# A change to a kernel

A Trainium2 kernel in raw Bass. Each change is traced through the code before it is run; then its result is given, and at the end why.

## The inputs

From the reference program:

~~~python
kernel_name = 'mk_gnn_preln_d2_gnn_r16_b816f7'
~~~

The reference program's inputs, by name, type and shape:

~~~text
x: float32 [6250, 128]
src: int32 [206250]
dst: int32 [206250]
L0_gnn_W_enc: float32 [128, 128]
L0_gnn_b_enc: float32 [128]
L0_gnn_msg_W1: float32 [2, 128, 256]
L0_gnn_msg_b1: float32 [2, 128]
L0_gnn_msg_W2: float32 [2, 128, 128]
L0_gnn_msg_b2: float32 [2, 128]
L0_gnn_upd_W: float32 [2, 128, 256]
L0_gnn_upd_b: float32 [2, 128]
L0_gnn_ln_g: float32 [2, 128]
L0_gnn_ln_b: float32 [2, 128]
L0_gnn_W_out: float32 [128, 128]
L0_gnn_b_out: float32 [128]
L1_gnn_Wl: float32 [3, 128, 128]
L1_gnn_bl: float32 [3, 128]
L1_gnn_Wr: float32 [3, 128, 128]
~~~

## The kernel

This version passes the check below. Parts that the changes do not touch are left out, as marked.

~~~python
from contextlib import ExitStack
import concourse.bass as bass
from concourse import mybir
F32 = mybir.dt.float32
BF16 = mybir.dt.bfloat16
F16 = mybir.dt.float16
I32 = mybir.dt.int32
F32R = mybir.dt.float32r
ALU = mybir.AluOpType
ACT = mybir.ActivationFunctionType
AX = mybir.AxisListType.X
N = 6250
E = 206250
D = 128
P = 125
NT = N // P
ET = E // P
PAIRS = ET // 2
L0 = 2
L1 = 3
EPS = 1e-5
PARTS = 3
ROW = PARTS * D
CP = 2
CROW = CP * D
TOP = 14
LP = 2
STACKED = 96
W = D + 1
CELL = 128
GROUP = 4
PAIRED = NT // 2
BODY = 2 * NT // GROUP
# ... lines 34 to 39 stand in the diff
UNIT_RING = 4
UNITS = 2 * NT // UNIT
WIDE = 112
SAMPLE = 33
RG = 4
RK = 10
COLS = RG * RK
BOTH = 2 * COLS
SORTS = NT // 2
FORE = RK // 2
WIN = 128 * RK
GW = 32
KS = (NT + 3) // 4
HALVES = [list(range(0, 6)), list(range(6, KS))]
SPARE = KS - 1
SPARE_J = 3
FULL = NT // 4
VISIT = [len(ks) for ks in HALVES]
SLOT = [0, 1, 2, 0, 1, 2, 3]
SPAN = [3, 4]
CELL_RING = 4
LEAD = 8
PAY = 30
KW = 14
TURNED = 2 * KS * RG
FOLD = NT // 4 * 2
MAGIC = 1.5 * 2.0 ** 23
assert ET % SAMPLE == 0 and BODY % RING == 0 and 4 * FULL + 2 == NT and KS == FULL + 1
assert NT * P == N and ET * P == E and NT % 2 == 0 and ET % 2 == 0
ENC, MSG, UPD_H, UPD_M, OUT, LIN_L, LIN_R = 0, 1, 5, 7, 9, 10, 13
NW = 16
CONSTANTS = 31
B_1, B_UPD, B_OUT, B_LIN = 0, 2, 4, 5
NB = 8
C_B2, C_G, C_B, C_ENC = 0, L0, 2 * L0, 3 * L0
NC = 3 * L0 + 1
LOADS = NW + L0 + NC + NB
PB = 5
TB = 10
NB_LOOPS = NT // TB
assert NB_LOOPS * TB == NT and TB % 2 == 0 and TB % PB == 0
DUOS = NT // 2
PER = TB // 2
TURN, MULT, SPLIT, LOW, TABLE = PER + 1, PER + 2, PER + 3, PER + 4, 2 * PER + 3
class Steps:
    def __init__(self, eng, sem):
        self.eng, self.sem, self.base, self.k, self.i, self.per = eng, sem, 0, 0, None, 0
    def now(self):
        return self.base + self.k if self.i is None else self.i * self.per + (self.base + self.k)
    def did(self, ins):
        ins.then_inc(self.sem, 1)
        self.k += 1
        return self.now()
    def after(self, value):
        self.eng.wait_ge(self.sem, value)
    def last(self):
        self.after(self.now())
    def enter(self, i, per):
        self.base, self.k, self.i, self.per = self.base + self.k, 0, i, per
    def leave(self, times):
        assert self.k == self.per, (self.k, self.per)
        self.base, self.k, self.i = self.base + times * self.per, 0, None
def build(nc, x, src, dst, W_enc, b_enc, msg_W1, msg_b1, msg_W2, msg_b2, upd_W, upd_b, ln_g, ln_b,
          W_out, b_out, Wl, bl, Wr, out):
    with ExitStack() as ctx:
# ... lines 105 to 111 left out
        cells_dram = nc.dram_tensor("cells_kept", [PAIRED, 128, 2 * NT * 126], F16, kind="Internal").ap()
# ... lines 113 to 145 left out
        before = sb("before", [P, P])
# ... lines 147 to 189 left out
        arena = sb("arena", [128, arena_words])
# ... lines 191 to 194 left out
        cells_r = cellr[0:P, :].rearrange("p (r c e) -> p r c e", r=UNIT_RING, c=UNIT)
        def carver(memory, words):
            at = [0]
            def carve(shape, dt=F32):
                n = 1
                for k in shape[1:]:
                    n *= k
                size = (n + 1) // 2 if dt in (BF16, F16) else n
                a = memory[0:shape[0], at[0]:at[0] + size]
                at[0] += size
                assert at[0] <= words, (at[0], words)
                if dt != F32:
                    a = a.bitcast(dt)[:, 0:n]
                dims = " ".join(f"d{k}" for k in range(1, len(shape)))
                return a.rearrange(f"p ({dims}) -> p {dims}", **{f"d{k}": shape[k] for k in range(1, len(shape))})
            return carve
        carve = carver(tabf[:, 0:(NW + L0) * D], (NW + L0) * D)
        squares = carve([128, 2 * L0 + 1, D])
        bias2 = carve([1, 2 * L0, D])
        bounds = carve([128, L0 + 1, D])
        bound, linear_bound = bounds[:, 0:L0], bounds[:, L0]
        raised = carve([128, L0, D])
        lifted = carve([128, L0, D])
        power = carve([128, L0, D])
        inverse = raised
        scalei = lifted.bitcast(I32)
        carve = carver(arena, STAGE_WORDS)
        hT = carve([128, 2, 2, 128])
        carve = carver(arena, STAGE_WORDS)
        aT = carve([128, 2, 2, 128])
        spread = carve([P, 3, 2, D])
        raws = carve([P, 3, 2, 2, D])
        selfm = carve([P, 3, 2, D])
        carve = carver(arena, arena_words)
        srci = carve([P, ET], I32)
        dsti = carve([P, ET], I32)
        sidx = carve([P, 2], I32)
        didx = carve([P, 2], I32)
        widx = carve([P, 2], I32)
        dcol = carve([P, 2])
        drep = carve([P, 2, P])
        same = carve([P, 2, P])
        earlier = carve([P, 2, P])
        nearl = carve([P, 2])
        wsel = carve([P, 2, 2])
        rows = carve([P, 2, 2, CP, D], F16)
        part = carve([P, 2, 2, D])
        msum = carve([P, 2, W])
        msg = carve([P, 2, W])
        carve = carver(arena, arena_words)
        toN = [carve([P, n * RG * CELL], F16) for n in SPAN]
        toB = [carve([STACKED, n * RG * CELL], F16) for n in SPAN]
        toE = [carve([128, n, RG, GW]) for n in SPAN]
        cur = carve([STACKED, 2, RG, D], F16)
        ovrows = carve([128, CP, D], F16)
        carve = carver(arena[:, STAGE_WORDS:], arena_words - STAGE_WORDS)
        slist = [[None, None], [None, None]]
        for n in range(2):
            slist[0][n] = carve([128, 2, 4 * RG * CELL], F16)
        msgs = carve([128, CELL_RING, RG, W + 1])
        carve = carver(tabf[:, NT * 2 * D:2 * half], 2 * half - NT * 2 * D)
        stack_in = [carve([CP * GW, RG, D], F16) for _ in range(2)]
# ... lines 257 to 263 stand in the diff
        carve = carver(Hf, NT * D)
        one_cell = carve([128, 2, COLS, NT], BF16)
        payload = carve([128, BOTH, PAY], BF16)
        one_slot1 = carve([128, COLS, CELL], BF16)
        carve = carver(AGGf, NT * W)
        one_slot0 = carve([128, COLS, CELL], BF16)
        ranks_bf = carve([128, 2, RG, RK * NT], BF16)
        prod = carve([128, COLS, NT], BF16)
        extra4 = carve([128, NT, RG, 2])
        one_slot = [one_slot0, one_slot1]
        carve = carver(tabf[:, (NW + L0) * D:half], half - (NW + L0) * D)
        from_slots = carve([128, RG, NT, KS], BF16)
        ovint = carve([128, RG, NT], I32)
        carve = carver(Hf, NT * D)
        dstl = carve([P, ET], I32)
        samp = carve([P, NT])
        carve = carver(AGGf, NT * W)
        less = carve([P, NT, RG * (NT + 2)], BF16)
        carve = carver(arena, arena_words)
        win = carve([128, 2, BOTH], I32)
        node = carve([128, 2, BOTH])
        s_of = carve([128, 2, BOTH])
        scale = carve([128, 2, BOTH])
        local = carve([128, BOTH])
        loops = carve([128, BOTH])
        inside = carve([128, 2, BOTH])
        group0 = carve([128, BOTH])
        group1 = carve([128, BOTH])
        off2 = carve([128, 2, BOTH, 2], BF16)
        to2 = carve([128, 2, BOTH, 2], BF16)
        q1 = carve([128, BOTH, 2], BF16)
        rank = carve([128, BOTH])
        selfe = carve([128, 2, BOTH])
        others = carve([128, 2, BOTH])
        selfto = carve([128, 2, BOTH])
        quot = carve([128, 2, 3, BOTH])
        first = carve([128, 2, 3, BOTH])
        keep = carve([128, BOTH])
        code = carve([128, BOTH])
        code2 = carve([128, BOTH, 2], BF16)
        one_k = carve([128, BOTH, KW], BF16)
        placing = carve([128, BOTH])
        slot0 = carve([128, BOTH])
        over = carve([128, BOTH], BF16)
        otot = carve([128, 2 * RG], BF16)
        oslot = carve([128, BOTH])
        slot1 = carve([128, BOTH, 2], BF16)
        rtot = carve([128, 2, RG, NT], BF16)
        Sb = carve([128, 2, 2, KS, RG], BF16)
        filled = carve([128, RG, NT * KS])
        ovf = carve([128, RG, NT])
        b2rep = carve([D, L0 + 1, P])
        counti = carve([128, 128], I32)
        rowi = carve([128, 1], I32)
        tilei = carve([128, 2, NT + 2], I32)
        junki = carve([P, 1], I32)
        STb = carve([TURNED, 2, 2, CELL], F16)
        starts_at = carve([128, RG, NT + 2])
        xn = carve([P, 2, D])
        psum = ctx.enter_context(nc.psum_tensor("psum", [128, 8, 512], F32))
        bank = [psum[:, k, :] for k in range(8)]
        psRank = psum[:, 0:RG, 0:RK * NT]
        psTot, psSlot, psTurn, psCount = bank[4], bank[5], bank[6], bank[7]
        psMsg, psA = [bank[1]] + bank[4:8], bank[2:4]
# ... lines 328 to 444 left out
        l_from = sem("linear_onehots_ready")
        l_C = sem("linear_counts_ready")
        l_Cc = sem("linear_counts_copied")
        l_sum = sem("linear_rows_summed")
        l_add = sem("linear_part_added")
        l_agg = sem("linear_aggregate_copied")
        l_keep = [sem(f"linear_counts_stored{b}") for b in range(RING)]
# ... lines 452 to 461 left out
        def hold(eng, name, s, value):
            eng.wait_ge(s, value)
            eng.sem_inc(gate[name], 1)
# ... lines 465 to 499 left out
        def pairs(a):
            return a.rearrange("p c (n e) -> p c n e", e=2)
        def columns(numbers, width, count):
            a = numbers[:, 0:width].rearrange("p (o n e) -> p o n e", o=1, e=2)
            return a.to_broadcast([128, count, width // 2, 2])
        def along(values, width):
            c = values.shape[1]
            return values.rearrange("p c (o e) -> p c o e", o=1).to_broadcast([128, c, width // 2, 2])
# ... lines 508 to 740 left out
        def sort_dve(dve, input_step):
# ... lines 742 to 755 left out
            def find_cells(m, v, tiles):
# ... lines 757 to 765 left out
                step.did(dve.tensor_tensor(loops, fr, to, ALU.is_equal))
# ... lines 767 to 787 left out
            def mark_cells(n, u, starting=False):
# ... lines 789 to 792 left out
                dve.tensor_tensor(pairs(one_cell[:, u]), columns(col1, NT, COLS), along(q1[:, u * COLS:(u + 1) * COLS], NT), ALU.is_equal
                                  ).then_inc(o_cell, 1)
            def pick_ranks(n, u):
                dve.wait_ge(o_rkc, n * 2 + 2)
                a = step.did(dve.tensor_tensor(pairs(prod), pairs(one_cell[:, u]),
                                               pairs(ranks_bf[:, u].rearrange("p g (k c) -> p (g k) c", c=NT)), ALU.mult))
# ... lines 799 to 804 left out
            def place(m, v, starting=False):
# ... lines 806 to 821 left out
                c = step.did(dve.tensor_tensor(pairs(one_k), columns(col1, KW, BOTH), along(code2, KW), ALU.is_equal))
# ... lines 823 to 827 left out
                step.did(dve.tensor_tensor(pairs(payload[:, :, 0:KW]), pairs(one_k), along(off2[:, v], KW), ALU.mult))
                step.did(dve.tensor_tensor(pairs(payload[:, :, KW:2 * KW]), pairs(one_k), along(to2[:, v], KW), ALU.mult))
            def pick_and_find(m, n, v, w, tiles, starting):
                def product(u):
                    return step.did(dve.tensor_tensor(pairs(prod), pairs(one_cell[:, u]),
                                                      pairs(ranks_bf[:, u].rearrange("p g (k c) -> p (g k) c", c=NT)), ALU.mult))
# ... lines 834 to 855 left out
                step.did(dve.tensor_tensor(loops, fr, to, ALU.is_equal))
# ... lines 857 to 897 left out
                c = step.did(dve.tensor_tensor(pairs(one_k), columns(col1, KW, BOTH), along(code2, KW), ALU.is_equal))
# ... lines 899 to 902 left out
                    dve.wait_ge(o_perm, m * 2)
                step.did(dve.tensor_copy(payload[:, :, 2 * KW], selfe[:, v]))
                step.did(dve.tensor_tensor(payload[:, :, 2 * KW + 1], over, s_of[:, v], ALU.mult))
                step.after(c)
                step.did(dve.tensor_tensor(pairs(payload[:, :, 0:KW]), pairs(one_k), along(off2[:, v], KW), ALU.mult))
                step.did(dve.tensor_tensor(pairs(payload[:, :, KW:2 * KW]), pairs(one_k), along(to2[:, v], KW), ALU.mult))
            def find_slots(m, starting=False):
                dve.wait_ge(o_ovr, m + 1)
                a = step.did(dve.scalar_tensor_tensor(out=oslot, in0=psOver, scalar=float(SPARE_J * GW + 1), in1=over, op0=ALU.add, op1=ALU.mult))
                step.after(a)
                a = step.did(dve.tensor_tensor(slot1, twice(slot0), twice(oslot), ALU.add))
                step.after(a)
                for u in range(2):
                    if not starting:
                        dve.wait_ge(o_perm, m * 2 + (u - 1))
                    dve.tensor_tensor(pairs(one_slot[u]), columns(col1, CELL, COLS), along(slot1[:, u * COLS:(u + 1) * COLS], CELL), ALU.is_equal
                                      ).then_inc(o_slot, 1)
            def sort_pair(m, n, v, starting, follow):
                if follow is None:
                    for u in range(2):
                        pick_ranks(n + u, u)
                    place(m, v, starting)
                else:
                    pick_and_find(m, n, v, 1 - v, follow, starting)
                    for u in range(2):
                        mark_cells(n + (u + 2), u)
                find_slots(m, starting)
            find_cells(0, 0, slice(0, 2))
            for u in range(2):
                mark_cells(u, u, True)
            dve.wait_ge(s_x, 32)
            for t in range(NT):
                input_step.did(dve.bn_stats(stats[:, t, :], X[:, t, :]))
            input_variance_dve(dve, input_step)
            sort_pair(0, 0, 0, True, slice(2, 4))
            dve.wait_ge(s_std, 1)
            a = input_step.did(dve.reciprocal(rstd[:], std[:]))
            input_step.after(a)
            dve.scalar_tensor_tensor(out=shift[:], in0=mean[:], scalar=-1.0, in1=rstd[:], op0=ALU.mult, op1=ALU.mult).then_inc(s_h, 1)
            sort_pair(1, 2, 1, False, slice(4, 6))
            with dve.Fori(0, SORTS // 2 - 1) as i:
                step.enter(i, 2 * (14 + 6 + 12 + 2))
                for k in range(2):
                    sort_pair(i * 2 + (k + 2), i * 4 + (2 * k + 4), k, False, bass.ds(i * 4 + (2 * k + 6), 2))
                step.leave(SORTS // 2 - 1)
            sort_pair(SORTS - 1, NT - 2, 0, False, None)
            dve.wait_ge(o_S, NT)
            spare = slice(SPARE_J * GW, (SPARE_J + 1) * GW)
            step.did(dve.tensor_scalar(filled, to_slots[:, :, 0:NT].rearrange("p g t k -> p g (t k)"), 0.0, None, ALU.is_gt))
            step.did(dve.tensor_reduce(selfs[:, 1:NT + 1], extra4[:, :, :, 0], AX, ALU.add))
            step.did(dve.scalar_tensor_tensor(out=ovf[spare], in0=extra4[spare, :, :, 1].rearrange("p t g -> p g t"), scalar=float(P),
                                              in1=from_slots[spare, :, :, SPARE], op0=ALU.mult, op1=ALU.add))
            step.last()
            step.did(dve.tensor_scalar(ovint[spare], ovf[spare], -1.0, 0.0, ALU.add, ALU.max))
            step.did(dve.tensor_reduce(placed[:, 1:2], selfs[:, 1:NT + 1], AX, ALU.add))
            step.last()
            dve.sem_inc(o_flag, 1)
            dve.tensor_reduce(placed[:, 0:1], filled.rearrange("p g e -> p (g e)"), AX, ALU.add).then_inc(o_flag, 1)
            dve.wait_ge(o_nless, 2)
            step.did(dve.tensor_scalar(missing[:, 0:1], psCount[0:1, 480:481], -1.0, float(E), ALU.mult, ALU.add))
            step.last()
# ... lines 964 to 969 stand in the diff
            return group_done(i, k, pos - at + last, extra)
        def cell(pos, c):
            return divmod(pos % BODY * GROUP + c, NT)
        def add_parts(i, k, u):
            return i * 2 + (k * (NT + 1) + (1 if u == 0 else 0) + 1)
        def part_sums(u, p, width):
            return psA[u][0:P, p * D:p * D + width].rearrange("p (o d) -> p o d", o=1)
        def visit_base(kk):
            return LEAD + sum(NT * VISIT[q % 2] for q in range(kk))
        def ahead(kk, lead):
            return {0: 0, 1: kk // 2, 2: 2 * kk, 3: 3 * (kk // 2)}[lead]
        def visit_done(i, kk, pos, lead=0):
            return i * VISIT[kk % 2] + (visit_base(kk) + ahead(kk, lead) + pos + 1)
        def before_visit(i, kk, pos, lead=0):
            n = VISIT[kk % 2]
            at = pos % n
            return visit_done(i, kk, pos - (n - 3 if at < 3 else 3 if at < 6 else n), lead)
        def part_of(at):
            return 0 if at < 3 else 1
        def part_end(kk, half):
            return 2 if half == 0 else VISIT[kk % 2] - 1
        def part_done(kk, tile, half):
            return LEAD + kk // 2 * (4 * NT + 1) + kk % 2 * 2 * NT + 2 * tile + half + 1
        def marks_done(kk, tile, half):
            return LEAD + kk * (2 * NT + 1) + 2 * tile + half + 1
        def positions(kk, half):
            return part_end(kk, half) - 3 * half + 1
        def tiles_before(kk, with_spare):
            return kk * NT + (kk // 2 if with_spare else 0)
        def part_sums(u, p, width):
            return psA[u][0:P, p * D:p * D + width].rearrange("p (o d) -> p o d", o=1)
        def cells_sp(sp, l):
            def lists(kk, w, half, at, free):
                sp.wait_ge(f_toN, free)
                ks = HALVES[kk % 2]
                k0, k1 = ks[3 * half], ks[part_end(kk, half)] + 1
                for a, rows in ((0, 128), (1, CP * GW)):
                    sp.dma_start(slist[w][half][0:rows, a, 0:(k1 - k0) * RG * CELL], slots_dram[at, a, k0:k1, :]
                                 .rearrange("o k e -> o (k e)").to_broadcast([rows, (k1 - k0) * RG * CELL])).then_inc(f_list[w][half], 16)
            def stack(w, at, free):
                sp.wait_ge(f_cur[1], free)
                sp.dma_start(stack_in[w].rearrange("q g d -> q (g d)"), stack_dram[at].rearrange("o p i g d -> (o p i) (g d)")).then_inc(f_stk[w], 16)
            for u in range(2):
                sp.wait_ge(o_store[u], 16 * (SORTS // 2 + 1))
            for w in range(2):
                if w and l == 0:
                    sp.wait_ge(s_h, 1 + NB_LOOPS)
                for half in range(2):
                    lists(2 * l, w, half, slice(1 + w, 2 + w), LEAD + l * (4 * NT + 1))
            for c in range(NB_LOOPS):
                sp.wait_ge(m_low, l * DUOS + (c + 1) * PER)
                for g in range(RG):
                    n = min(GW, P - g * GW)
                    sp.dma_start(stack_dram[c * TB:(c + 1) * TB, :, 0:n, g, :].rearrange("t p i d -> i (t p) d"),
                                 TABH[g * GW:g * GW + n, 1, c * TB:(c + 1) * TB].rearrange("i t p d -> i (t p) d")).then_inc(f_stack[c // 2], 16)
                if c == 2:
                    sp.wait_ge(f_stack[0], 128 * (l + 1))
                    for w in range(2):
                        stack(w, slice(w, w + 1), 1 + tiles_before(2 * l, False))
            sp.wait_ge(f_stack[1], 128 * (l + 1))
            for h in range(2):
# ... lines 1031 to 1071 left out
        def cells_pool(pool, l):
# ... lines 1073 to 1086 left out
            hold(pool, "pool", f_table, 16 * PAIRED * (l + 1))
# ... lines 1088 to 1160 left out
                        for pos in range(n):
                            act.wait_ge(f_gat, i * (2 * n) + visit_done(w, kk, pos, 2))
                            act.wait_ge(f_sca, i * (2 * n) + before_visit(w, kk, pos))
                            act.activation(msgs[:, SLOT[pos], :, 0:D], psCell[SLOT[pos]].rearrange("p (c d) -> p c d", d=D), ACT.Relu
                                           ).then_inc(f_msg, 1)
                            if pos == 0:
                                own_rows(1, w, None, i * (2 * n) + visit_done(w - 1, kk, n - 1, 2))
                            if pos == 3:
                                own_rows(0, 1 - w, i * 16 + 16 * (kk * (NT // 2) + (kk // 2 if w else 0) + 1 + w), i * (2 * n) + visit_done(w, kk, 2, 2))
        def cells_dve(dve, l):
            for h in range(2):
                kk = 2 * l + h
                n = VISIT[h]
                def by_node(i, w, tile, half):
                    v = (w + tile) % 2
                    spare = kk // 2 if (v, half) == (0, 0) else 0
                    dve.wait_ge(f_list[v][half], i * 32 + 32 * (kk * (NT // 2) + spare + (w + tile) // 2 + 1))
                    dve.wait_ge(f_gat, i * (2 * n) + visit_done(w + tile - 1, kk, part_end(kk, half), 2))
                    span = slice(0, positions(kk, half) * RG * CELL)
                    dve.tensor_scalar(toN[half][:, span], slist[v][half][0:P, 0, span], row1[0:P, :], None, ALU.is_equal)
                    dve.tensor_scalar(toB[half][0:CP * GW, span], slist[v][half][0:CP * GW, 1, span], row32[:], None, ALU.is_equal).then_inc(f_toN, 1)
                def by_slot(i, w, tile, half):
                    count = positions(kk, half)
                    grid = [128, count, RG, GW]
                    at = slice(w + tile, w + tile + 1) if isinstance(i, int) else bass.ds(i * 2 + (w + tile), 1)
                    k0 = HALVES[h][3 * half]
                    dve.wait_ge(f_sca, i * (2 * n) + visit_done(w + tile - 1, kk, part_end(kk, half)))
                    dve.tensor_tensor(toE[half][:, 0:count], col1[:, 0:GW].rearrange("p (o u e) -> p o u e", o=1, u=1).to_broadcast(grid),
                                      to_slots[:, :, at, k0:k0 + count].rearrange("p g o k -> p (o k) g").rearrange("p k (g e) -> p k g e", e=1)
                                      .to_broadcast(grid), ALU.is_equal).then_inc(f_toE, 1)
                def sums(half, at, done, before):
                    hold(dve, "dve", f_sca, done)
                    hold(dve, "dve", f_add[1 - half], before)
                    dve.tensor_tensor(AGGs[:, at, :], AGGs[:, at, :], part_sums(half, 0, W), ALU.add).then_inc(f_add[half], 1)
                if h == 0:
                    dve.wait_ge(m_self, (l + 1) * DUOS)
                    dve.wait_ge(m_low, (l + 1) * DUOS)
                    by_node(0, 0, 0, 0)
                dve.wait_ge(f_toE, LEAD + kk * (2 * NT + 1))
                by_slot(0, 0, 0, 0)
                with dve.Fori(0, NT // 2) as i:
                    for w in range(2):
                        by_node(i, w, 0, 1)
                        sums(1, bass.ds(i * 2 + w, 1), i * (2 * n) + visit_done(w - 1, kk, n - 1), i * 2 + (kk * NT + w + 1))
                        by_slot(i, w, 0, 1)
                        by_node(i, w, 1, 0)
                        sums(0, bass.ds(i * 2 + (w + 1), 1), i * (2 * n) + visit_done(w, kk, 2), i * 2 + (kk * (NT + 1) + w + 2))
                        by_slot(i, w, 1, 0)
                sums(1, slice(NT, NT + 1), visit_done(NT - 1, kk, n - 1), (kk + 1) * NT + 1)
            dve.wait_ge(f_add[1], 1 + 2 * (l + 1) * (NT + 1))
            dve.wait_ge(f_add[0], 1 + 2 * (l + 1) * NT)
            dve.sem_inc(s_agg, 1)
        def kept_chunk(i, l, c):
            return i * (UNITS // 2) + ((l - 1) * PAIRED * (UNITS // 2) + c)
        def linear_sp(sp, l):
            if l == 0:
                with sp.Fori(0, PAIRED) as i:
                    for pos in range(BODY):
                        sp.wait_ge(l_Cc, group_done(i, 0, pos))
                        sp.dma_start(cells_dram[bass.ds(i, 1), :, pos * GROUP * 126:(pos + 1) * GROUP * 126].rearrange("o p e -> (o p) e"),
                                     cells[:, pos % RING].rearrange("p c e -> p (c e)")).then_inc(l_keep[pos % RING], 16)
# ... lines 1222 to 1227 stand in the diff
                        sp.wait_ge(l_cast[e], kept_chunk(i, l, c) + 1)
                    sp.dma_start(kept[c % KEPT_BUFFERS], cells_dram[bass.ds(i, 1), :, c * KEPT * 126:(c + 1) * KEPT * 126]
                                 .rearrange("o p e -> (o p) e")).then_inc(l_load[c % KEPT_BUFFERS], 16)
            if l < L1 - 1:
                with sp.Fori(0, PAIRED) as i:
                    loads(i)
                return
            for b in range(NB_LOOPS):
                with sp.Fori(b * PER, (b + 1) * PER) as i:
                    loads(i)
                if b:
                    sp.wait_ge(p_done, (NT + 1) * l + 1 + TB * b)
                    store_result(sp, slice((b - 1) * TB, b * TB))
        def widen(eng, copy, i, l, q):
            c, e = divmod(q, 2)
            rounds = UNITS // 2 // KEPT_BUFFERS
            eng.wait_ge(l_load[c % KEPT_BUFFERS], i * (16 * rounds) + (16 * ((l - 1) * PAIRED * rounds + c // KEPT_BUFFERS + 1)))
            eng.wait_ge(l_unit, i * UNITS + ((l - 1) * PAIRED * UNITS + q + 1))
            held = kept[c % KEPT_BUFFERS][0:P, e * UNIT * 126:(e + 1) * UNIT * 126]
            copy(cells_r[:, q % UNIT_RING], held.rearrange("p (c e) -> p c e", c=UNIT)).then_inc(l_cast[e], 1)
        def linear_pool(pool, l):
            def own_slots(tile, u):
                at = u * NT
                for a in range(2):
                    pool.tensor_copy(curS2[:, at:at + 4 * FULL, a, :].rearrange("p (k j) e -> p k j e", j=RG),
                                     regroup[:, a, :, tile, 0:FULL].rearrange("p j o k -> p k j o").to_broadcast([128, FULL, RG, 2]))
                    o = pool.tensor_copy(curS2[:, at + 4 * FULL:at + NT, a, :], regroup[:, a, 0:2, tile, FULL].to_broadcast([128, 2, 2]))
                o.then_inc(l_own, 1)
            def far_rows(i, u):
                hold(pool, "pool", l_ovd[u], i + (l * PAIRED + 1))
                pool.tensor_copy(ovcur[:, u:u + 1], ovidx[:, bass.ds(i * 2 + u, 1)]).then_inc(l_ovi, 1)
                hold(pool, "pool", l_ovi, i * 2 + (l * NT + u + 1))
                pool.indirect_dma_start(ovrow[:, u, :], None, rows_dram, bass.IndirectOffsetOnAxis(ap=ovcur[:, u:u + 1], axis=0)
                                        ).then_inc(l_ovr[u], 16)
            if l == 0:
                pool.memset(cells[96:128], 0.0).then_inc(l_clear, 1)
                hold(pool, "pool", l_clear, 1)
                hold(pool, "pool", l_list, 16)
                pool.memset(regroup[:, :, :, NT, :], 0.0).then_inc(l_clear, 1)
                hold(pool, "pool", l_clear, 2)
                pool.tensor_copy(ovto[:], regroup[:, 1, SPARE_J, 0:NT, SPARE]).then_inc(l_clear, 1)
                hold(pool, "pool", s_tab, (l + 1) * NB_LOOPS)
                own_slots(slice(0, 1), 0)
            hold(pool, "pool", h_rows, 32 * NB_LOOPS * (l + 1))
            with pool.Fori(0, PAIRED) as i:
                if l:
                    for u in range(2):
# ... lines 1275 to 1292 stand in the diff
                pe.wait_ge(l_ovr[u], i * 16 + 16 * (l * PAIRED + 1))
                pe.wait_ge(l_ovo[u], i + (l * PAIRED + 1))
                pe.matmul(psA[u][0:P, 0:D], ovone[:, u, 0:P], ovrow[:, u, :], start=False, stop=False, skip_group_check=True).then_inc(l_ovd[u], 1)
            def total(i, pos):
                pe.wait_ge(l_Cc, group_done(i, 0, pos))
                for u in range(2):
                    if pos == LAST[u]:
                        far_total(i, u)
                for u in range(2):
                    if pos == FIRST[u]:
                        pe.wait_ge(l_agg, i * 2 + (l * (NT + 1) + u + 2))
                for c in range(GROUP):
                    u, t = cell(pos, c)
                    m = pe.matmul(psA[u][0:P, 0:LP * D], cells[0:P, pos % RING, c, 0:P], TABL[:, t].rearrange("p c d -> p (c d)"),
                                  start=t == 0, stop=t == NT - 1, skip_group_check=True)
                m.then_inc(l_sum, 1)
            def total_kept(i, q):
                c, e = divmod(q, 2)
                pe.wait_ge(l_cast[e], i * (UNITS // 2) + ((l - 1) * PAIRED * (UNITS // 2) + c + KEPT_BUFFERS + 1))
                u, first = divmod(q * UNIT, NT)
                if first == 0:
                    pe.wait_ge(l_agg, i * 2 + (l * (NT + 1) + u + 2))
                if first + UNIT == NT:
                    far_total(i, u)
                for k in range(UNIT):
                    m = pe.matmul(psA[u][0:P, 0:2 * D], cells_r[:, q % UNIT_RING, k, 0:P], TABR[:, first + k].rearrange("p c d -> p (c d)"),
                                  start=first + k == 0, stop=first + k == NT - 1, skip_group_check=True)
                m.then_inc(l_unit, 1)
            if l:
                pe.wait_ge(s_tab, (l + 1) * NB_LOOPS)
                with pe.Fori(0, PAIRED) as i:
                    for q in range(UNITS):
                        total_kept(i, q)
                return
            for pos in range(2):
                count(0, pos)
            with pe.Fori(0, PAIRED) as i:
                for pos in range(BODY):
                    count(i, pos + 2)
                    total(i, pos)
        def linear_act(act, l):
            if l:
                with act.Fori(0, PAIRED) as i:
                    for q in range(0, UNITS, 2):
                        widen(act, act.copy, i, l, q)
                return
            act.wait_ge(l_clear, 2)
            with act.Fori(0, PAIRED) as i:
                for pos in range(BODY):
                    act.wait_ge(l_C, group_done(i, l, pos, 2))
                    act.wait_ge(l_sum, before_it(i, l, pos, RING))
                    act.wait_ge(l_keep[pos % RING], i * (16 * BODY // RING) + (16 * (pos // RING) + 16))
# ... lines 1345 to 1358 stand in the diff
                dve.tensor_scalar(ovone[:, u, :], colg[:], ovto[:, bass.ds(i * 2 + u, 1)], None, ALU.is_equal).then_inc(l_ovo[u], 1)
            def finish(i, at, u):
                mean_of = invdegs if l else invdegs0
                hold(dve, "dve", l_agg, i * 2 + (l * (NT + 1) + (2 if u == 0 else 1) + 2))
                dve.scalar_tensor_tensor(out=AGGs[:, at, 0:D], in0=acc[:, u:u + 1, :], scalar=mean_of[:, at], in1=AGGs[:, at, 0:D],
                                         op0=ALU.mult, op1=ALU.add).then_inc(p_done, 1)
            def sums(i, at, u, pos):
                hold(dve, "dve", l_sum, group_done(i, l, pos))
                add = add_parts(i, l, u)
                dve.scalar_tensor_tensor(out=acc[:, u:u + 1, :], in0=Hs[:, at, :], scalar=selfs[0:P, at], in1=part_sums(u, 1, D),
                                         op0=ALU.mult, op1=ALU.add).then_inc(l_add, 1)
                hold(dve, "dve", l_add, add)
                dve.tensor_tensor(acc[:, u:u + 1, :], acc[:, u:u + 1, :], part_sums(u, 0, D), ALU.add).then_inc(l_agg, 1)
                finish(i, at, u)
            def sums_kept(i, at, u, q):
                hold(dve, "dve", l_unit, i * UNITS + ((l - 1) * PAIRED * UNITS + q + 1 + UNIT_RING))
                dve.scalar_tensor_tensor(out=acc[:, u:u + 1, :], in0=Hs[:, at, :], scalar=selfs[0:P, at], in1=part_sums(u, 1, D),
                                         op0=ALU.mult, op1=ALU.add).then_inc(l_add, 1)
                hold(dve, "dve", l_add, add_parts(i, l, u))
                dve.tensor_tensor(acc[:, u:u + 1, :], acc[:, u:u + 1, :], part_sums(u, 0, D), ALU.add).then_inc(l_agg, 1)
                finish(i, at, u)
            if l:
                with dve.Fori(0, PAIRED) as i:
                    for q in range(1, UNITS, 2):
                        widen(dve, dve.tensor_copy, i, l, q)
                        if q in (1, UNITS // 2 + 1):
                            far_onehots(i, q // (UNITS // 2))
                        if q == 3:
                            sums_kept(i, bass.ds(i * 2, 1), 1, -1)
                        if q == UNITS // 2 + 3:
                            sums_kept(i, bass.ds(i * 2 + 1, 1), 0, UNITS // 2 - 1)
                sums_kept(PAIRED, slice(NT, NT + 1), 1, -1)
                dve.wait_ge(p_done, (NT + 1) * (l + 1))
                dve.sem_inc(s_agg, 1)
# ... lines 1393 to 1409 stand in the diff
        def general_sp(sp, k):
            if k < L0:
                sp.wait_ge(m_low, (k + 1) * DUOS)
            else:
                sp.wait_ge(s_tab, (k - L0 + 1) * NB_LOOPS)
            sp.dma_start(srci, src.rearrange("(p t) -> p t", p=P)).then_inc(s_e, 16)
            sp.dma_start(dsti, dst.rearrange("(p t) -> p t", p=P)).then_inc(s_e, 16)
            sp.wait_ge(s_const, 1)
            if k:
                sp.wait_ge(g_back, 32 * k)
            for u in range(2):
                sp.dma_start(sums_dram[u][0:N, :].rearrange("(t p) d -> p t d", p=P),
                             zrow[:].rearrange("p (o d) -> p o d", o=1).to_broadcast([P, NT, W])
                             ).then_inc(g_zero, 16)
            if k < L0:
                for n in range(2):
                    sp.dma_start(table_dram[n].rearrange("(t p) d -> p t d", p=P),
                                 TABH[:, n].rearrange("p t c d -> p t (c d)")).then_inc(g_zero, 16)
            for u in range(2):
                sp.wait_ge(g_add[k // 2][u], added(k) + 16 * PAIRS)
            for u, to in enumerate((AGG, AGG1) if k < L0 else GSUM):
                sp.dma_start(to, sums_dram[u][0:N, 0:to.shape[2]].rearrange("(t p) d -> p t d", p=P)).then_inc(g_back, 16)
        def general_pool(pool, k):
            hold(pool, "pool", s_e, 32 * (k + 1))
            pool.memset(msg[:, :, D:W], 1.0)
            if k >= L0:
                hold(pool, "pool", h_rows, 32 * NB_LOOPS * (k + 1 - L0))
            hold(pool, "pool", g_zero, 32 * (k + 1 + min(k + 1, L0)))
            for u in range(2):
                pool.dma_start(sums_dram[u][N:N + P, :], zrow[:]).then_inc(g_add[k // 2][u], 16)
            tables = 2 if k < L0 else 1
            done = 2 * PAIRS * k + 2
            with pool.Fori(0, PAIRS) as i:
                hold(pool, "pool", g_msg, i * 2 + done)
                hold(pool, "pool", g_widx, i * 2 + done)
                for u in range(2):
                    pool.tensor_copy(sidx[:, u:u + 1], srci[:, bass.ds(i * 2 + u, 1)])
                    pool.tensor_copy(didx[:, u:u + 1], dsti[:, bass.ds(i * 2 + u, 1)]).then_inc(g_idx, 1)
                hold(pool, "pool", g_idx, i * 2 + done)
                for u in range(2):
                    if k >= L0:
                        pool.indirect_dma_start(part[:, u, 0, :], None, rows_dram, bass.IndirectOffsetOnAxis(ap=sidx[:, u:u + 1], axis=0)
                                                ).then_inc(rows_got(k)[u], 16)
                        continue
                    for n in range(tables):
                        pool.indirect_dma_start(rows[:, u, n].rearrange("p c d -> p (c d)"), None, table_dram[n],
                                                bass.IndirectOffsetOnAxis(ap=(sidx, didx)[n][:, u:u + 1], axis=0)
                                                ).then_inc(rows_got(k)[u], 16)
                for u in range(2):
                    hold(pool, "pool", g_cp, i * 2 + (u + 1 + done))
                    hold(pool, "pool", g_add[k // 2][u], i * 16 + added(k))
                    pool.indirect_dma_start(sums_dram[u], bass.IndirectOffsetOnAxis(ap=widx[:, u:u + 1], axis=0),
                                            msum[:, u, :], None, compute_op=ALU.add).then_inc(g_add[k // 2][u], 16)
        def general_pe(pe, k):
            done = 2 * PAIRS * k + 2
            with pe.Fori(0, PAIRS) as i:
                for u in range(2):
                    pe.wait_ge(g_drep, i * 2 + (u - 1 + done))
                    pe.wait_ge(g_same, i * 2 + done)
                    pe.transpose(psD[u][0:P, 0:P], drep[:, u, :], ident[0:P, 0:P]).then_inc(g_dT, 1)
                for u in range(2):
# ... lines 1471 to 1828 left out
        def general_dve(dve, step, k):
            tables = 2 if k < L0 else 1
            done = 2 * PAIRS * k + 2
            with dve.Fori(0, PAIRS) as i:
# ... lines 1833 to 1841 left out
                for u in range(2):
                    dve.wait_ge(g_dT, i * 2 + (u - 1 + done))
                    dve.tensor_scalar(same[:, u, :], psD[u][0:P, 0:P], dcol[:, u:u + 1], None, ALU.is_equal).then_inc(g_same, 1)
# ... lines 1845 to 1929 left out
        def _(pool):
# ... lines 1931 to 1964 left out
            for empty in (l_from, l_C, l_Cc, l_sum):
                pool.sem_inc(empty, BODY)
# ... lines 1967 to 2123 left out
~~~

## The check

Each version is built for the chip and then run in the instruction-level simulator with its race detector on. The run must end, and the outputs must be finite and agree with the reference within bounds. A version can fail by a data race, a semaphore race, a deadlock, NaN or inf, wrong values, a read of memory that it has not written, or a refusal by the build. The simulator fills memory that was never written with NaN and refuses most reads of bytes that still belong to an earlier tile.

## Change 1, to the kernel above

~~~diff
--- before.py
+++ after.py
@@ -34,6 +34,9 @@
 FIRST = [0, NT // GROUP]
 LAST = [(NT - 1) // GROUP, BODY - 1]
 RING = 5
+MARKED = [4, 4, 4, 4, 4, 5]
+BATCH = len(MARKED)
+BEGIN = [sum(MARKED[:n]) for n in range(BATCH + 1)]
 KEPT = 10
 KEPT_BUFFERS = 5
 UNIT = 5
@@ -257,7 +260,7 @@
         for n in range(2):
             slist[1][n] = carve([128, 2, 4 * RG * CELL], F16)
         carve = carver(arena, arena_words)
-        oneE = carve([128, RING, GROUP, 2, 126], BF16)
+        oneE = carve([128, 2, max(MARKED) * GROUP, 2, 126], BF16)
         cells = carve([128, RING, GROUP, 126], F16)
         curS2 = carve([128, 2 * NT, 2, 2], BF16)
         kept = [arena[:, STAGE_WORDS + n * kept_words:STAGE_WORDS + (n + 1) * kept_words].bitcast(F16) for n in range(KEPT_BUFFERS)]
@@ -964,6 +967,10 @@
             dve.tensor_scalar(missingi[:], missing[:, 0:1], 0.0, None, ALU.is_gt).then_inc(o_flag, 1)
         def group_done(i, k, pos, extra=0):
             return i * BODY + (BODY + k * (PAIRED * BODY + extra) + pos + 1)
+        def batch_of(pos):
+            return max(n for n in range(BATCH) if BEGIN[n] <= pos)
+        def marked(i, n):
+            return i * BATCH + (BODY + n + 1)
         def before_it(i, k, pos, buffers, extra=0):
             at = pos % BODY
             last = at - buffers if at >= buffers else max(q for q in range(BODY) if q % buffers == at) - BODY
@@ -1222,6 +1229,8 @@
                 for kept_slot in l_keep:
                     sp.wait_ge(kept_slot, 16 + 16 * (PAIRED * BODY // RING))
                 return
+            if l == 1:
+                sp.wait_ge(l_sum, group_done(PAIRED, 0, -1))
             def loads(i):
                 for c in range(UNITS // 2):
                     for e in range(2):
@@ -1275,18 +1284,21 @@
                         far_rows(i, u)
                 else:
                     far_rows(i, 0)
-                    hold(pool, "pool", l_from, group_done(i, l, -1, 2))
+                    hold(pool, "pool", l_from, marked(i, -1))
                     own_slots(bass.ds(i * 2 + 1, 1), 1)
                     far_rows(i, 1)
-                    hold(pool, "pool", l_from, group_done(i, l, LAST[0], 2))
+                    hold(pool, "pool", l_from, marked(i, batch_of(LAST[0])))
                     own_slots(bass.ds(i * 2 + 2, 1), 0)
         def linear_pe(pe, l):
             def count(i, pos):
                 b = pos % BODY % RING
-                pe.wait_ge(l_from, group_done(i, l, pos, 2))
+                n = batch_of(pos % BODY)
+                if pos % BODY == BEGIN[n]:
+                    pe.wait_ge(l_from, marked(i, n + BATCH * (pos // BODY)))
                 pe.wait_ge(l_Cc, before_it(i, l, pos, RING))
                 for c in range(GROUP):
-                    m = pe.matmul(psMsg[b][0:P, c * P:(c + 1) * P], oneE[:, b, c, 0, 0:P], oneE[:, b, c, 1, 0:P],
+                    at = (pos % BODY - BEGIN[n]) * GROUP + c
+                    m = pe.matmul(psMsg[b][0:P, c * P:(c + 1) * P], oneE[:, n % 2, at, 0, 0:P], oneE[:, n % 2, at, 1, 0:P],
                                   start=True, stop=True, skip_group_check=True)
                 m.then_inc(l_C, 1)
             def far_total(i, u):
@@ -1345,14 +1357,14 @@
                     act.copy(cells[0:P, pos % RING, :, 0:P], psMsg[pos % RING][0:P, 0:GROUP * P].rearrange("p (c d) -> p c d", d=P)
                              ).then_inc(l_Cc, 1)
         def counts_dve(dve, l):
-            def onehots(i, pos):
+            def onehots(i, n):
                 for u in range(2):
-                    if pos == FIRST[u]:
+                    if n == batch_of(FIRST[u]):
                         dve.wait_ge(l_own, i * 2 + (l * (NT + 1) + u + 1))
-                dve.wait_ge(l_C, before_it(i, l, pos, RING, 2))
+                dve.wait_ge(l_C, group_done(i, l, BEGIN[n - 1] - 1 if n else BEGIN[BATCH - 1] - 1 - BODY) if n != 1 else group_done(i, l, -1))
                 for a, numbers in enumerate((col1, colg)):
-                    o = dve.tensor_tensor(pairs(oneE[:, pos % RING, :, a, :]), columns(numbers, 126, GROUP),
-                                          along(curS2[:, pos * GROUP:(pos + 1) * GROUP, a, :], 126), ALU.is_equal)
+                    o = dve.tensor_tensor(pairs(oneE[:, n % 2, 0:MARKED[n] * GROUP, a, :]), columns(numbers, 126, MARKED[n] * GROUP),
+                                          along(curS2[:, BEGIN[n] * GROUP:BEGIN[n + 1] * GROUP, a, :], 126), ALU.is_equal)
                 o.then_inc(l_from, 1)
             def far_onehots(i, u):
                 hold(dve, "dve", l_ovd[u], i + (l * PAIRED + 1))
@@ -1393,17 +1405,16 @@
                 return
             dve.wait_ge(l_clear, 3)
             with dve.Fori(0, PAIRED) as i:
-                for pos in range(BODY):
-                    onehots(i, pos)
+                for n in range(BATCH):
+                    onehots(i, n)
                     for u in range(2):
-                        if pos == FIRST[u] + 2:
+                        if n == batch_of(FIRST[u]):
                             far_onehots(i, u)
-                    if pos == 4:
+                    if n == 1:
                         sums(i, bass.ds(i * 2, 1), 1, -1)
-                    if pos == LAST[0] + 5:
+                    if n == batch_of(LAST[0]) + 1:
                         sums(i, bass.ds(i * 2 + 1, 1), 0, LAST[0])
-            for pos in range(2):
-                onehots(PAIRED, pos)
+            onehots(PAIRED, 0)
             sums(PAIRED, slice(NT, NT + 1), 1, -1)
             dve.wait_ge(p_done, (NT + 1) * (l + 1))
             dve.sem_inc(s_agg, 1)
~~~

### Trace

1. Hunks in order.
 - Constants: `MARKED = [4,4,4,4,4,5]`, `BATCH = 6`, `BEGIN = [0,4,8,12,16,20,25]`.
 - `oneE` goes from `[128, RING, GROUP, 2, 126]` to `[128, 2, 20, 2, 126]` in `arena`, so `cells` and `curS2` move up.
 - Helpers `batch_of` and `marked`.
 - `linear_sp`: a wait on `l_sum` at l == 1.
 - `linear_pool`: the two `l_from` holds now count batches.
 - `count`: one `l_from` wait per batch, and new operand indices.
 - `onehots`: one call per batch, with new waits on `l_own` and `l_C`.
 - DVE loop: six batches; `far_onehots` and `sums` are re-placed; the epilogue marks one batch.

2. Constants. NT = 50, BODY = 25, PAIRED = 25, FIRST = [0,12], LAST = [12,24]. `MARKED` sums to 25. The largest batch has 20 cells, which is the new dimension. In `count`, the largest index is (24-20)*4+3 = 19, inside it.

3. Values of `l_from`. Pool starts it at BODY = 25. Each `onehots` adds 1, so after batch n of trip i it is 25+6i+n+1 = `marked(i, n)`. PE at pos 25 (in trip i) takes n = 0 and waits for `marked(i, 6)` = 6i+32 = `marked(i+1, 0)`. Pos 26 is no batch start and uses the same batch. The prologue `count(0,0)` waits for 26 and `count(0,1)` follows it in queue order. Positions 4, 8, 12, 16, 20 each wait. The last trip needs `marked(24,6)` = 176, and DVE reaches 25+150+1 = 176 with `onehots(PAIRED, 0)`. Counts agree exactly.

4. Is a half of `oneE` rewritten while PE reads it? BATCH is even, so half n%2 was last used two batches before.
 - n = 0: batch 4 of the previous trip ends at 19. The code gives BEGIN[5]-1-25 = -6, which is pos 19 of trip i-1.
 - n = 1: batch 5 ends at 24, and the code waits for pos -1.
 - n = 2: BEGIN[1]-1 = 3. n = 3: 7. n = 4: 11. n = 5: 15, the end of batch 3.
 On trip 0 the values are 20 and 25, met by the 25 already added. Matmuls complete in program order, as the Trainium skill's page on TensorE states, so `l_C` on the last matmul of each group covers all earlier reads.

5. `curS2`. Batch 3 covers cells 48 to 63, which spans both tiles. `batch_of(12)` = 3, so it waits for `l_own` >= 2i+2; batch 0 waits for 2i+1. Batch 2 ends at cell 47. Pool rewrites cells 50..99 after `marked(i,-1)`, all of the previous trip, and cells 0..49 after `marked(i,3)`, the last reader of cells 48 and 49. The last write, of tile 50, takes `l_own` to 51; `onehots(25,0)` wants 51. Its regroup data is the zeroed column NT.

6. Can the larger batches block? DVE before batch 1 of trip i needs counts to 24 of trip i-1; PE issues those at its pos 22, with batch 5 already marked. `sums` at n == 1 needs total(i-1,24), and in front of it PE needs count(i-1,26), hence batch 0 of trip i, marked at n = 0. That total also needs `far_onehots(i-1,1)`, done at n = 3.
 Batch 2 needs count 3, behind total(i,0). That needs `l_agg` from `sums` at n = 4 of the previous trip, done. Batch 4 needs count 11, which follows total(i,8) and needs batch 2. Then `sums` u = 0 needs total(i,12), behind count 14, batch 3, marked. total(i,12) needs the `l_agg` of `sums` at n == 1, done, and `far_onehots(i,0)`, done at n = 0. Batch 5 needs count 15, PE pos 13, batch 3 again.

7. Pool side of the cycle. `far_rows(i,1)` holds for far_total(i-1,1), in total(i-1,24), which step 6 shows reachable with batch 0 of trip i. `own_slots` for the next tile then needs only batch 3 of trip i. `far_onehots(i,0)` needs total(i-1,12), already awaited by `sums` at n = 4; `far_onehots(i,1)` needs total(i-1,24), awaited at n = 1. Epilogue: total(24,24) needs count(24,26), given by `onehots(25,0)`, and the closing `sums` waits for `l_sum` 650. No cycle appears.

8. Order of aggregates. `sums` still alternates u = 1, u = 0, and its number per trip is unchanged, so `l_add`, `l_agg`, `p_done` and the gate counts keep their values. `psA[0]` is read after total 12 and rewritten only after the `l_agg` wait at total(i+1,0).

9. Space. Words per partition: `oneE` 5040 (before 2520), `cells` 1260, `curS2` 200, total 6500. The layout carved for the cell visits already takes toN 1792, toB 1792, toE 896, cur 512, ovrows 128 = 5120, and slist and msgs above STAGE_WORDS add 6176. If STAGE_WORDS clears the first set, the arena holds well over 6500 words. Its definition is left out.

10. Overlap with `kept`, which begins at STAGE_WORDS. Suppose that is 5120. Before, 3980 words stayed below; now `cells` (5040..6300) and `curS2` (6300..6500) reach kept[0] to kept[2]. Could SP's l = 1 loads overwrite them? `sp.wait_ge(l_sum, group_done(PAIRED, 0, -1))` is 650 = 25+625, the last total. PE issues the two surplus counts before it. PE waited for `l_from` 176, behind DVE's last write of `oneE`, behind `l_own` 51 and Pool's last write. ACT's copies lie behind `l_Cc`, and the DMAs out of `cells` behind the closing `l_keep` waits. At l = 2 nothing here is rewritten. All accesses are covered.

11. The opposite end: `pool.memset(cells[96:128], 0.0)` comes before Pool's `s_tab` hold. It now covers words 5040..6300, where slist[0][0] is read by DVE on partitions up to 124 in the earlier layers. Before, it covered 2520..3780, which met toE's words on the same partitions, so some order behind the cell visits was needed already. Whether that order includes DVE's last `by_node` read lies in Pool's left-out lines. `f_list` waits account for each list load through the extra one, so no unconsumed list DMA shows. Batches of `oneE` are written after `l_own`, hence after `s_tab` and the finished updates. This stays the open risk.

12. Operand legality. The DVE output is [128, 16 or 20, 63, 2] BF16 with the same rank as before; `columns` and `along` take the matching count, and `curS2` yields the same number of cells. Batch 5 takes 80..99, in bounds. Matmul operands remain 125-wide slices in SBUF.

13. Weighing. Counts, parities, trip boundaries and tail agree, and no deadlock or stale half is found. The riskiest new access is the kept load over the moved `cells` and `curS2`, closed by the `l_sum` wait for 650. The memset over old list words is only possible trouble in unprinted order. The forecast is a pass.

Verdict before the run: it passes the check (chance of passing: 80 in 100).

### Result

The version passed the check.

## Why change 1 passed

A near version failed with a data race:

~~~text
RaceCondition: Single-core race (core 0)
WRITE(arena) without proper synchronization with prior op READ(arena) which is PE instruction #77560, but this WRITE is only synchronized with PE instructions through #77558. The current op is SDMA packets on HWDGE queue of SP (qSPDynamicHW) engines 0,1,2,3,4,5,6,7,8,9,10,11,12,13,14,15 (#2174 on engine 0).
Prior Instruction I-8573 :  PE Matmult out=[dt.float32@psum_set+1536:[[4096, 125], [1, 256]]] in=[dt.float16@tabf_set+9984:[[38400, 125], [1, 256]], dt.float16@arena_set+11214:[[23616, 125], [1, 125]]] start_tensor_calc=False stop_tensor_calc=False tile_size=(128, 128) tile_position=(0, 0) 
[cut]
~~~

From that version to this one:

~~~diff
--- before.py
+++ after.py
@@ -1230,4 +1230,6 @@
                     sp.wait_ge(kept_slot, 16 + 16 * (PAIRED * BODY // RING))
                 return
+            if l == 1:
+                sp.wait_ge(l_sum, group_done(PAIRED, 0, -1))
             def loads(i):
                 for c in range(UNITS // 2):
~~~

The easiest break is space. `oneE` doubles from 2520 to 5040 words, so `cells` moves to words 5040..6300 and `curS2` to 6300..6500. `kept`, carved at `STAGE_WORDS`, now overlaps them. In the passing kernel this group ended at 3980, likely below `STAGE_WORDS`.

The near version lacks only `sp.wait_ge(l_sum, group_done(PAIRED, 0, -1))`. Its message names an SP DMA write to `arena` against a PE read at fp16 offset 11214. That is 10080 + 9 * 126: ring slot 2, cell 1. Output 1536 is `psA[1]`, and `tabf` offset 9984 is 39 * 256, so the read belongs to `total(i, 22)`, likely in the last trip.

SP's stores wait on `l_Cc`, which proves that ACT copied the counts, and the `l_keep` waits prove that the stores finished. Neither proves that PE's sums have read `cells`. The last copy needs `count(24, 24)`, issued just before `total(24, 22)`. That likely explains synchronisation through #77558 while #77560 was uncovered.

The added wait asks for 25 + 625 = 650, reached only when the last total's final matmul completes. Matmuls complete in program order (a skill page), so every earlier read is done. Batch counts and the parity of the `oneE` halves also agree.

On a chip. No chip run of this version is shown, and a pass in the simulator leaves that open.

The trace in hindsight. The forecast was right. Step 10 decided it: it found the `kept` overlap and closed it with the wait for 650.

Its layout was a supposition, "Suppose that is 5120" and "kept[0] to kept[2]". The message gives a row of 23616 fp16, or 11808 words; less the 6176 words of the upper carve, `STAGE_WORDS` is likely 5632. With 630-word buffers the overlap then reaches `kept[0]` and `kept[1]` only. The first named read being cell 1, not cell 0, fits this. The conclusion stands.

Step 9 rested on the unprinted `STAGE_WORDS`; 11808 words settle the space. Step 11's doubt about the memset rested on left-out Pool lines; the pass settles it for the simulator only. The recounted values 176, 51 and 650 hold.

To carry over. When a buffer grows inside a hand-carved arena, work out which later view its moved neighbours now overlap, and check that the later view's first DMA write waits for the last reader of those bytes. A wait for the copy or store stage does not cover matmuls that read the same bytes and that the copy had not waited for.
